# A change to a kernel

A Trainium2 kernel in Tile for eight cores. Each change is traced through the code before it is run; then its result is given, and at the end why.

## The inputs

From the reference program:

~~~python
kernel_name = 'mk_prb_d1_jaxref_r4_0970cb'
_drawn_inputs = setup_float32
def setup_float32(seed: int=0):
    np.random.seed(seed)
    _w = jnp.asarray
    def _L0_attn_setup():
        import jax, jax.numpy as jnp
        import numpy as np
        B, L, D = (2, 512, 256)
        H, HD = (16, 64)
        LD = 64
        key = jax.random.key(0)
        ks = jax.random.split(key, 6)
        s = lambda fan_in: 1.0 / np.sqrt(fan_in)
        x_bld = jax.random.normal(ks[0], (B, L, D), dtype=jnp.float32)
        Wq = jax.random.normal(ks[1], (D, H, HD), dtype=jnp.float32) * s(D)
        Wkv_down = jax.random.normal(ks[2], (D, LD), dtype=jnp.float32) * s(D)
        Wk_up = jax.random.normal(ks[3], (LD, H, HD), dtype=jnp.float32) * s(LD)
        Wv_up = jax.random.normal(ks[4], (LD, H, HD), dtype=jnp.float32) * s(LD)
        Wout = jax.random.normal(ks[5], (H, HD, D), dtype=jnp.float32) * s(H * HD)
        return {'x_bld': x_bld, 'Wq': Wq, 'Wkv_down': Wkv_down, 'Wk_up': Wk_up, 'Wv_up': Wv_up, 'Wout': Wout}
    _L0_attn_in = _L0_attn_setup()
    def _L0_ffn_setup():
        import jax, jax.numpy as jnp
        import numpy as np
        D_MODEL = 256
        key = jax.random.key(0)
        k_x, k_w, k_a1, k_a2 = jax.random.split(key, 4)
        x = jax.random.normal(k_x, (4, 512, D_MODEL), dtype=jnp.float32)
        weight = jax.random.normal(k_w, (D_MODEL, D_MODEL), dtype=jnp.float32) * 0.02
        aux_weight1 = jax.random.normal(k_a1, (D_MODEL, D_MODEL), dtype=jnp.float32) * 0.02
        aux_weight2 = jax.random.normal(k_a2, (D_MODEL, D_MODEL), dtype=jnp.float32) * 0.02
        bias = jnp.zeros((D_MODEL,), dtype=jnp.float32)
        return {'x': x, 'weight': weight, 'aux_weight1': aux_weight1, 'aux_weight2': aux_weight2, 'bias': bias}
    _L0_ffn_in = _L0_ffn_setup()
    _d = {'L0_attn_x_bld': _L0_attn_in['x_bld'], 'L0_attn_Wq': _L0_attn_in['Wq'], 'L0_attn_Wkv_down': _L0_attn_in['Wkv_down'], 'L0_attn_Wk_up': _L0_attn_in['Wk_up'], 'L0_attn_Wv_up': _L0_attn_in['Wv_up'], 'L0_attn_Wout': _L0_attn_in['Wout'], 'L0_ffn_weight': _L0_ffn_in['weight'], 'L0_ffn_aux_weight1': _L0_ffn_in['aux_weight1'], 'L0_ffn_aux_weight2': _L0_ffn_in['aux_weight2'], 'L0_ffn_bias': _L0_ffn_in['bias']}
    _x0 = _d['L0_attn_x_bld']
    _d['L0_attn_x_bld'] = jax.random.normal(jax.random.fold_in(jax.random.key(0), 1), (8, 1024, 256), dtype=_x0.dtype)
    del _x0
    return _d
def setup_float32(seed=0):
    import zlib
    import numpy as np
    out = dict(_drawn_inputs(seed))
    spreads = {'L0_ffn_bias': (0.0, 0.1)}
    factors = {}
    for name, (base, spread) in spreads.items():
        noise = np.random.default_rng([zlib.crc32(name.encode()), seed]).standard_normal(out[name].shape)
        drawn = base * np.exp(spread * noise) if base else spread * noise
        out[name] = jnp.asarray(drawn.astype(out[name].dtype))
    for name, factor in factors.items():
        out[name] = (out[name] * factor).astype(out[name].dtype)
    return out
def setup_inputs():
    return {k: jnp.asarray(v).astype(jnp.bfloat16) for k, v in setup_float32(0).items()}
~~~

## The kernel

This version passes the check below.

~~~python
from contextlib import ExitStack
import concourse.tile as tile
from concourse import bass, mybir
from concourse.libnrt import PhysicalAddress
from concourse.replica_groups import get_dma_mask_from_physical, logical_to_physical_core_id
BF = mybir.dt.bfloat16
F32 = mybir.dt.float32
ACT = mybir.ActivationFunctionType
ALU = mybir.AluOpType
ET = mybir.EngineType
AX = mybir.AxisListType
NC = 4
ORDER = (3, 2, 1, 0)
LAST = ORDER[-1]
R_LO, R_HI = 1e-30, 1e18
WIDE = (3, 2)
def input_shard_spec():
    return {"L0_attn_x_bld": (("core_a", "core_b", "hbm"), None, None)}
def kernel(tc, ins, outs):
    nc = tc.nc
    x = ins["L0_attn_x_bld"]
    out = outs[0]
    msgs = [[2 * c, 2 * c + 1] for c in ORDER[:-1]] + [[2 * LAST], [2 * LAST + 1]]
    with tc.sbuf_pool(name="const", bufs=1) as cp:
        recv = [cp.tile([128, 8, 256 * len(m) + (8 if m is msgs[-1] else 0)], BF, name=f"recv{i}")
                for i, m in enumerate(msgs)]
        recvx = cp.tile([128, 8, 2048], BF, name="recvx")
        flags = recv[NC][:, :, 256:264]
        nc.gpsimd.memset(flags, 1.0)
        with (
            tc.sbuf_pool(name="pp", bufs=9) as pp,
            tc.psum_pool(name="ps", bufs=1) as sps,
            tc.psum_pool(name="po", bufs=1) as ops,
            tc.psum_pool(name="pm", bufs=1) as mps,
            tc.collective(replica_groups=[list(range(8))], shared_outs=[r[:] for r in recv] + [recvx[:]],
                          sems=NC + 2) as cc,
            tc.manual_schedule(engines={ET.PE, ET.Activation, ET.DVE, ET.Pool}),
        ):
            t = body(tc, nc, cc, ins, x, out, recv, recvx, cp, pp, sps, ops, mps)
        guard(tc, nc, cp, out, recv[NC], recvx, t)
def guard(tc, nc, cp, out, last, recvx, t):
    lim = cp.tile([128, 4], F32, name="lim")
    bad = cp.tile([128, 1], F32, name="bad")
    one = cp.tile([128, 1], F32, name="one")
    cnt = cp.tile([1, 1], mybir.dt.int32, name="cnt")
    f = last[:, :, 256:264]
    nc.vector.memset(one[:], 1.0)
    nc.vector.tensor_reduce(out=lim[:, 0:1], in_=f[:, :, 0:4], axis=AX.XY, op=ALU.min)
    nc.vector.tensor_reduce(out=lim[:, 1:2], in_=f[:, :, 4:8], axis=AX.XY, op=ALU.max)
    nc.vector.tensor_scalar(out=lim[:, 2:3], in0=lim[:, 0:1], scalar1=R_LO, scalar2=None, op0=ALU.is_ge)
    nc.vector.scalar_tensor_tensor(out=bad[:], in0=lim[:, 1:2], scalar=R_HI, in1=lim[:, 2:3], op0=ALU.is_le, op1=ALU.mult)
    with tc.psum_pool(name="pg", bufs=1) as gps:
        pc = gps.tile([1, 1], F32, name="pc")
        nc.tensor.matmul(pc[:], lhsT=bad[:], rhs=one[:], start=True, stop=True)
        nc.vector.tensor_copy(out=cnt[:], in_=pc[:])
    good = nc.values_load(cnt[0:1, 0:1], skip_runtime_bounds_check_because="only compared, never an address")
    with tc.If(good < 128):
        exact(tc, nc, out, recvx, t)
def exact(tc, nc, out, recvx, t):
    with (
        tc.sbuf_pool(name="fb", bufs=1) as fp,
        tc.psum_pool(name="fs", bufs=1) as fs,
        tc.psum_pool(name="fm", bufs=1) as fm,
    ):
        ident, wqk, wvo, wd_sb, wf, bias_sb = t["ident"], t["wqk"], t["wvo"], t["wd_sb"], t["wf"], t["bias_sb"]
        nc.vector.tensor_copy(out=recvx[:, 0, :], in_=t["x_sb"][:].rearrange("p a b -> p (a b)"))
        xw = fp.tile([128, 1, 2048], BF, name="xw")
        xn = fp.tile([128, 256], BF, name="fxn")
        xnT, latT, lat_aug, xf = t["xnT"], t["latT"], t["lat_aug"], t["xf"]
        st = fp.tile([128, 6], F32, name="fst")
        mv = fp.tile([128, 2], F32, name="fmv")
        rs = fp.tile([128, 1], F32, name="frs")
        yacc = fp.tile([128, 8, 256], F32, name="yacc")
        wj = fp.tile([128, 2, 1, 128], BF, name="wj")
        wvj = fp.tile([128, 1, 256], BF, name="wvj")
        qj = fp.tile([128, 1024], BF, name="qj")
        ss = fp.tile([128, 1024], F32, name="ss")
        nm = fp.tile([128, 1], F32, name="nm")
        p = fp.tile([128, 1024], BF, name="fp")
        pT = fp.tile([128, 128], BF, name="fpT")
        r = fp.tile([128, 1], F32, name="fr")
        on = fp.tile([128, 128], BF, name="fon")
        oT = fp.tile([128, 128], BF, name="foT")
        hb = fp.tile([128, 256], F32, name="fhb")
        ob = fp.tile([128, 8, 256], BF, name="ob")
        with tc.For_i(0, 8, 1) as b:
            nc.vector.tensor_copy(out=xw[:], in_=recvx[:, bass.ds(b, 1), :])
            for i in range(8):
                xt = xw[:, 0, i * 256:(i + 1) * 256]
                nc.vector.bn_stats(out=st[:], in_=xt)
                nc.vector.bn_aggr(out=mv[:], in_=st[:])
                nc.gpsimd.tensor_scalar_add(rs[:], mv[:, 1:2], 1e-5)
                nc.gpsimd.tensor_tensor(out=rs[:], in0=rs[:], in1=t["nhalf"][:, 0:1], op=ALU.pow)
                nc.vector.tensor_scalar(out=xn[:], in0=xt, scalar1=mv[:, 0:1], scalar2=rs[:], op0=ALU.subtract,
                                        op1=ALU.mult)
                tok = slice(i * 128, (i + 1) * 128)
                for c in range(2):
                    pt = fm.tile([128, 128], BF, name="t")
                    nc.tensor.transpose(pt[:], xn[:, c * 128:(c + 1) * 128], ident[:])
                    nc.vector.tensor_copy(out=xnT[:, c, tok], in_=pt[:])
                pl = fm.tile([128, 256], F32, name="m")
                for c in range(2):
                    nc.tensor.matmul(pl[:, 0:128], lhsT=wd_sb[:, c].rearrange("p a l -> p (a l)"), rhs=xnT[:, c, tok],
                                     start=(c == 0), stop=(c == 1))
                nc.vector.tensor_copy(out=latT[:, tok], in_=pl[:, 0:128])
                pl = fm.tile([128, 256], F32, name="m")
                for c in range(2):
                    nc.tensor.matmul(pl[:, 0:64], lhsT=xnT[:, c, tok], rhs=wd_sb[:, c, 0, :], start=(c == 0), stop=(c == 1))
                nc.vector.tensor_copy(out=lat_aug[:, i, 0:64], in_=pl[:, 0:64])
                pl = fm.tile([128, 256], F32, name="m")
                for c in range(2):
                    nc.tensor.matmul(pl[:], lhsT=xnT[:, c, tok], rhs=wf[:, c, :], start=(c == 0), stop=(c == 1))
                nc.vector.tensor_add(hb[:], pl[:], bias_sb[:])
                nc.scalar.activation(out=hb[:], in_=hb[:], func=ACT.Tanh)
                nc.vector.tensor_add(yacc[:, i, :], hb[:], xt)
            with tc.For_i(0, 8, 1) as j:
                nc.vector.tensor_copy(out=wj[:], in_=wqk[:, :, bass.ds(j, 1), :])
                nc.vector.tensor_copy(out=wvj[:], in_=wvo[:, bass.ds(j, 1), :])
                for i in range(4):
                    pl = fm.tile([128, 256], F32, name="m")
                    for c in range(2):
                        nc.tensor.matmul(pl[:], lhsT=wj[:, c, 0, :], rhs=xnT[:, c, i * 256:(i + 1) * 256],
                                         start=(c == 0), stop=(c == 1))
                    nc.vector.tensor_copy(out=qj[:, i * 256:(i + 1) * 256], in_=pl[:])
                for qt in range(8):
                    nk = (qt + 1) * 128
                    for s in range(2):
                        h = slice(s * 64, s * 64 + 64)
                        sp = fs.tile([128, 1024], F32, name="sp")
                        for k0 in range(0, nk, 512):
                            k1 = min(nk, k0 + 512)
                            nc.tensor.matmul(sp[:, k0:k1], lhsT=qj[h, qt * 128:(qt + 1) * 128], rhs=latT[h, k0:k1],
                                             start=True, stop=True)
                        nc.scalar.activation(out=ss[:, 0:nk], in_=sp[:, 0:nk], func=ACT.Copy, scale=0.125)
                        nc.gpsimd.affine_select(out=ss[:, nk - 128:nk], in_=ss[:, nk - 128:nk], pattern=[[-1, 128]],
                                                compare_op=ALU.is_ge, fill=-3.0e38, base=0, channel_multiplier=1)
                        nc.vector.tensor_reduce(out=nm[:], in_=ss[:, 0:nk], axis=AX.X, op=ALU.max, negate=True)
                        nc.scalar.activation(out=p[:, 0:nk], in_=ss[:, 0:nk], func=ACT.Exp, bias=nm[:])
                        po = fm.tile([128, 65], F32, name="o")
                        for kb in range(qt + 1):
                            pt = fm.tile([128, 128], BF, name="t")
                            nc.tensor.transpose(pt[:], p[:, kb * 128:(kb + 1) * 128], ident[:])
                            nc.vector.tensor_copy(out=pT[:], in_=pt[:])
                            nc.tensor.matmul(po[:], lhsT=pT[:], rhs=lat_aug[:, kb, :], start=(kb == 0), stop=(kb == qt))
                        nc.vector.reciprocal(out=r[:], in_=po[:, 64:65])
                        nc.vector.tensor_scalar_mul(on[:, h], po[:, 0:64], r[:])
                    pt = fm.tile([128, 128], BF, name="t")
                    nc.tensor.transpose(pt[:], on[:], ident[:])
                    nc.vector.tensor_copy(out=oT[:], in_=pt[:])
                    pl = fm.tile([128, 256], F32, name="m")
                    nc.tensor.matmul(pl[:], lhsT=oT[:], rhs=wvj[:, 0, :], start=True, stop=True)
                    nc.vector.tensor_add(yacc[:, qt, :], pl[:], yacc[:, qt, :])
            nc.vector.tensor_copy(out=ob[:], in_=yacc[:])
            nc.sync.dma_start(out=out[bass.ds(b, 1)].rearrange("b (t p) d -> p (b t) d", p=128), in_=ob[:])
def body(tc, nc, cc, ins, x, out, recv, recvx, cp, pp, sps, ops, mps):
    warm = cp.tile([128, 512], BF, name="warm")
    nc.vector.memset(warm[:], 0.0)
    x_sb = cp.tile([128, 8, 256], BF, name="x_sb")
    xr = x[0].rearrange("(t p) d -> p t d", p=128)
    kw_sb = cp.tile([64, 1024], BF, name="kw_sb")
    wv_sb = cp.tile([64, 1024], BF, name="wv_sb")
    wq_sb = cp.tile([128, 2, 1024], BF, name="wq_sb")
    wqr = ins["L0_attn_Wq"].rearrange("(c p) h k -> p c (h k)", p=128)
    wd_sb = cp.tile([128, 2, 2, 64], BF, name="wd_sb")
    wdr = ins["L0_attn_Wkv_down"].rearrange("(c p) l -> p c l", p=128)
    wo_sb = cp.tile([128, 8, 256], BF, name="wo_sb")
    w1_sb = cp.tile([128, 2, 256], BF, name="w1_sb")
    w2_sb = cp.tile([128, 2, 256], BF, name="w2_sb")
    w3_sb = cp.tile([128, 2, 256], BF, name="w3_sb")
    bias_sb = cp.tile([128, 256], BF, name="bias_sb")
    ident = cp.tile([128, 128], BF, name="ident")
    def ld_x(i, eng):
        eng.dma_start(out=x_sb[:, 2 * i:2 * i + 2, :], in_=xr[:, 2 * i:2 * i + 2, :])
    ld_x(3, nc.sync)
    nc.scalar.dma_start(out=kw_sb[:], in_=ins["L0_attn_Wk_up"].rearrange("c h k -> c (h k)"))
    ld_x(0, nc.sync)
    nc.scalar.dma_start(out=wq_sb[:, :, 0:512], in_=wqr[:, :, 0:512])
    ld_x(1, nc.sync)
    nc.scalar.dma_start(out=wd_sb[:, :, 0, :], in_=wdr)
    ld_x(2, nc.sync)
    nc.sync.dma_start(out=wq_sb[:, :, 512:1024], in_=wqr[:, :, 512:1024])
    nc.sync.dma_start(out=wv_sb[:], in_=ins["L0_attn_Wv_up"].rearrange("c h k -> c (h k)"))
    nc.sync.dma_start(out=wo_sb[:], in_=ins["L0_attn_Wout"].rearrange("(j s) k o -> (s k) j o", s=2))
    nc.sync.dma_start(out=w1_sb[:], in_=ins["L0_ffn_weight"].rearrange("(c p) o -> p c o", p=128))
    nc.sync.dma_start(out=w2_sb[:], in_=ins["L0_ffn_aux_weight1"].rearrange("(c p) o -> p c o", p=128))
    nc.sync.dma_start(out=w3_sb[:], in_=ins["L0_ffn_aux_weight2"].rearrange("(c p) o -> p c o", p=128))
    nc.sync.dma_start(out=bias_sb[:], in_=ins["L0_ffn_bias"][None, :].to_broadcast([128, 256]))
    nhalf = cp.tile([128, 2], F32, name="nhalf")
    nc.gpsimd.memset(nhalf[:], -0.5)
    nc.gpsimd.memset(ident[:], 1.0)
    nc.gpsimd.affine_select(out=ident[:], in_=ident[:], pattern=[[-1, 128]], compare_op=ALU.is_equal,
                            fill=0.0, base=0, channel_multiplier=1)
    wkbd = cp.tile([128, 8, 128], BF, name="wkbd")
    wvbd = cp.tile([128, 8, 128], BF, name="wvbd")
    nc.vector.memset(wkbd[:], 0.0)
    nc.vector.memset(wvbd[:], 0.0)
    lat_aug = cp.tile([128, 8, 65], BF, name="lat_aug")
    nc.vector.memset(lat_aug[:, :, 64:65], 1.0)
    flip = [0]
    def stage(shape, dt):
        flip[0] += 1
        n = ("m", "s0", "o", "s1", "s2")[flip[0] % 5]
        return {"m": mps, "o": ops, "s2": s2ps}.get(n, sps).tile(shape, dt, name=n)
    bank = ["m"]
    def misc(shape, dt):
        return {"m": mps, "o": ops}.get(bank[0], late_pool[0]).tile(shape, dt, name=bank[0])
    late_pool = [None]
    wide = ExitStack()
    s2ps = wide.enter_context(tc.psum_pool(name="ps2", bufs=1))
    narrow = ExitStack()
    def split_slot():
        wide.close()
        late_pool[0] = narrow.enter_context(tc.psum_pool(name="pl", bufs=1))
    st = cp.tile([128, 8, 6], F32, name="st")
    mv = cp.tile([128, 8, 2], F32, name="mv")
    rstd = cp.tile([128, 8, 1], F32, name="rstd")
    xn = cp.tile([128, 8, 256], BF, name="xn")
    xnT = cp.tile([128, 2, 1024], BF, name="xnT")
    def ln_stats(i):
        for t in (2 * i, 2 * i + 1):
            nc.vector.bn_stats(out=st[:, t, :], in_=x_sb[:, t, :])
            nc.vector.bn_aggr(out=mv[:, t, :], in_=st[:, t, :])
        t2 = slice(2 * i, 2 * i + 2)
        nc.gpsimd.tensor_scalar_add(rstd[:, t2, :], mv[:, t2, 1:2], 1e-5)
        nc.gpsimd.tensor_tensor(out=rstd[:, t2, :], in0=rstd[:, t2, :], in1=nhalf[:, :, None], op=ALU.pow)
    def ln_norm(i, eng):
        for t in (2 * i, 2 * i + 1):
            eng.tensor_scalar(out=xn[:, t, :], in0=x_sb[:, t, :], scalar1=mv[:, t, 0:1],
                              scalar2=rstd[:, t, :], op0=ALU.subtract, op1=ALU.mult)
    def evac(eng, out_, in_):
        if eng == "A":
            nc.scalar.copy(out=out_, in_=in_)
        else:
            nc.vector.tensor_copy(out=out_, in_=in_)
    def xn_t(i, alloc, eng):
        pt = alloc([128, 2, 2, 128], BF)
        for c in range(2):
            for k in range(2):
                nc.tensor.transpose(pt[:, c, k, :], xn[:, 2 * i + k, c * 128:(c + 1) * 128], ident[:])
        evac(eng, xnT[:, :, i * 256:(i + 1) * 256], pt[:].rearrange("p c k q -> p c (k q)"))
    wqT = cp.tile([128, 8, 2, 128], BF, name="wqT")
    wqk = cp.tile([128, 2, 8, 128], BF, name="wqk")
    wvo = cp.tile([128, 8, 256], BF, name="wvo")
    w12T = cp.tile([128, 2, 256], BF, name="w12T")
    w1T = cp.tile([128, 2, 256], BF, name="w1T")
    wf = cp.tile([128, 2, 256], BF, name="wf")
    xf = cp.tile([128, 8, 256], F32, name="xf")
    def kv_t(dst, src, alloc, engs):
        pt = alloc([128, 8, 64], BF)
        for j in range(8):
            nc.tensor.transpose(pt[:, j, :], src[:, j * 128:(j + 1) * 128], ident[0:64, 0:64])
        for a in range(2):
            for s in range(2):
                h = slice(s * 64, s * 64 + 64)
                evac(engs[a], dst[h, 4 * a:4 * a + 4, h], pt[h, 4 * a:4 * a + 4, :])
    def wq_t(jj, alloc, eng):
        pt = alloc([128, 2, 2, 128], BF)
        for k in range(2):
            for c in range(2):
                nc.tensor.transpose(pt[:, k, c, :], wq_sb[:, c, (2 * jj + k) * 128:(2 * jj + k + 1) * 128], ident[:])
        evac(eng, wqT[:, 2 * jj:2 * jj + 2].rearrange("p a b c -> p (a b c)"), pt[:].rearrange("p a b c -> p (a b c)"))
    def wqk_mm(half, c, alloc, eng):
        pw = alloc([128, 4, 128], F32)
        for i in range(4):
            j = 4 * half + i
            nc.tensor.matmul(pw[:, i, :], lhsT=wqT[:, j, c, :], rhs=wkbd[:, j, :], start=True, stop=True)
        evac(eng, wqk[:, c, 4 * half:4 * half + 4, :], pw[:])
    latT = cp.tile([128, 1024], BF, name="latT")
    def lat(i, alloc, engs):
        pl = alloc([128, 384], F32)
        q = slice(i * 256, i * 256 + 256)
        for c in range(2):
            nc.tensor.matmul(pl[:, 0:256], lhsT=wd_sb[:, c, :, :].rearrange("p a l -> p (a l)"),
                             rhs=xnT[:, c, q], start=(c == 0), stop=(c == 1))
        for k in range(2):
            t = 2 * i + k
            for c in range(2):
                nc.tensor.matmul(pl[:, 256 + 64 * k:320 + 64 * k], lhsT=xnT[:, c, t * 128:(t + 1) * 128],
                                 rhs=wd_sb[:, c, 0, :], start=(c == 0), stop=(c == 1))
        evac(engs[0], latT[:, q], pl[:, 0:256])
        evac(engs[1], lat_aug[:, 2 * i:2 * i + 2, 0:64], pl[:, 256:384].rearrange("p (a b) -> p a b", a=2))
    def wvo_mm(i, eng="D"):
        pw = misc([128, 2, 256], F32)
        for k in range(2):
            nc.tensor.matmul(pw[:, k, :], lhsT=wvbd[:, 2 * i + k, :], rhs=wo_sb[:, 2 * i + k, :], start=True, stop=True)
        evac(eng, wvo[:, 2 * i:2 * i + 2], pw[:])
    def w1_t():
        pt = misc([128, 2, 2, 128], BF)
        for c in range(2):
            for k in range(2):
                nc.tensor.transpose(pt[:, k, c, :], w1_sb[:, c, k * 128:(k + 1) * 128], ident[:])
        nc.vector.tensor_copy(out=w1T[:].rearrange("p a b -> p (a b)"), in_=pt[:].rearrange("p a b c -> p (a b c)"))
    def wf_mm(dst, lh, rh):
        pw = misc([128, 2, 256], F32)
        for m in range(2):
            for c in range(2):
                nc.tensor.matmul(pw[:, m, :], lhsT=lh[:, c, m * 128:(m + 1) * 128], rhs=rh[:, c, :],
                                 start=(c == 0), stop=(c == 1))
        nc.vector.tensor_copy(out=dst[:], in_=pw[:])
    hbs = {}
    def ffn_a(i):
        pf = misc([128, 2, 256], F32)
        for k in range(2):
            for c in range(2):
                t = 2 * i + k
                nc.tensor.matmul(pf[:, k, :], lhsT=xnT[:, c, t * 128:(t + 1) * 128], rhs=wf[:, c, :],
                                 start=(c == 0), stop=(c == 1))
        hbs[i] = cp.tile([128, 2, 256], F32, name=f"hb{i}")
        nc.vector.tensor_add(hbs[i][:], pf[:], bias_sb[:, None, :].to_broadcast([128, 2, 256]))
    def ffn_b(i):
        nc.scalar.activation(out=hbs[i][:], in_=hbs[i][:], func=ACT.Tanh)
        nc.gpsimd.tensor_add(xf[:, 2 * i:2 * i + 2, :], hbs[i][:], x_sb[:, 2 * i:2 * i + 2, :])
    qT = cp.tile([128, NC, 8, 256], BF, name="qT")
    def qproj(c, j, eng="D", alloc=misc):
        pq = alloc([128, 2, 256], F32)
        for i in range(2):
            for k in range(2):
                nc.tensor.matmul(pq[:, i, :], lhsT=wqk[:, k, j + i, :], rhs=xnT[:, k, c * 256:(c + 1) * 256],
                                 start=(k == 0), stop=(k == 1))
        evac(eng, qT[:, c, j:j + 2, :], pq[:])
    rall = cp.tile([128, NC, 8, 2, 2], F32, name="rall")
    outt = cp.tile([128, NC, 2, 256], BF, name="outt")
    on2 = [cp.tile([128, 2, 8, 128], BF, name=f"on{i}") for i in range(2)]
    oT2 = [cp.tile([128, 8, 256], BF, name=f"oT{i}") for i in range(2)]
    ons = {c: on2[ORDER.index(c) % 2] for c in range(NC)}
    oTs = {c: oT2[ORDER.index(c) % 2] for c in range(NC)}
    outl = cp.tile([128, 264], BF, name="outl")
    lims = outl[:, 256:264]
    def y_half(c, qb):
        py = misc([128, 256], F32)
        for j in range(8):
            nc.tensor.matmul(py[:], lhsT=oTs[c][:, j, qb * 128:(qb + 1) * 128], rhs=wvo[:, j, :],
                             start=(j == 0), stop=(j == 7))
        nc.vector.tensor_add(outt[:, c, qb], py[:], xf[:, 2 * c + qb, :])
    def send(ci, c, tt):
        lo, hi = tt[0] - 2 * c, tt[-1] - 2 * c + 1
        for arm in tc.SwitchCoreId([ET.Pool, ET.SP], n=128):
            me = arm.logical % 8
            base = arm.logical - me
            dst = logical_to_physical_core_id(base, arm.node_id_4)
            dpa = PhysicalAddress.from_phys(dst, node_id=arm.node_id_4)
            if me == 0:
                orr = out.rearrange("b (t p) d -> p b t d", p=128)
                nc.sync.dma_start(out=orr[:, 0, tt[0]:tt[-1] + 1, :],
                                  in_=outl[:, None, 0:256] if ci == NC else outt[:, c, lo:hi])
            else:
                mask = get_dma_mask_from_physical(arm.pa.phys, dst)
                src = outl[:] if ci == NC else outt[:, c, lo:hi].rearrange("p a b -> p (a b)")
                cc.remote_dma(recv[ci][:, me], src, remote_sem=cc.sems[ci],
                              pid=dpa.pnc, routing_id=dpa.rid, dma_engine_mask=mask)
    def receive(ci, tt, engs):
        for arm in tc.SwitchCoreId([ET.Pool, ET.SP, ET.Activation], n=128):
            me = arm.logical % 8
            base = arm.logical - me
            dst = logical_to_physical_core_id(base, arm.node_id_4)
            if me == 0:
                cc.wait_entry_barrier(synchronizes=[recv[ci][:]])
                inc = 0
                for r in range(1, 8):
                    p = logical_to_physical_core_id(base + r, arm.node_id_4)
                    inc += bin(get_dma_mask_from_physical(p, dst)).count("1")
                cc.wait_inc(cc.sems[ci], inc, acquire=[recv[ci][:]])
                orr = out.rearrange("b (t p) d -> p b t d", p=128)
                for i, t in enumerate(tt):
                    engs[i].dma_start(out=orr[:, 1:8, t, :], in_=recv[ci][:, 1:8, i * 256:(i + 1) * 256])
                if ci == NC:
                    nc.gpsimd.tensor_copy(out=recv[NC][:, 0, 256:264], in_=outl[:, 256:264])
    def send_x():
        for arm in tc.SwitchCoreId([ET.Pool], n=128):
            me = arm.logical % 8
            base = arm.logical - me
            dst = logical_to_physical_core_id(base, arm.node_id_4)
            dpa = PhysicalAddress.from_phys(dst, node_id=arm.node_id_4)
            if me != 0:
                mask = get_dma_mask_from_physical(arm.pa.phys, dst)
                cc.remote_dma(recvx[:, me], x_sb[:].rearrange("p a b -> p (a b)"), remote_sem=cc.sems[NC + 1],
                              pid=dpa.pnc, routing_id=dpa.rid, dma_engine_mask=mask)
    def receive_x():
        for arm in tc.SwitchCoreId([ET.Pool], n=128):
            me = arm.logical % 8
            base = arm.logical - me
            dst = logical_to_physical_core_id(base, arm.node_id_4)
            if me == 0:
                cc.wait_entry_barrier(synchronizes=[recvx[:]])
                inc = 0
                for r in range(1, 8):
                    p = logical_to_physical_core_id(base + r, arm.node_id_4)
                    inc += bin(get_dma_mask_from_physical(p, dst)).count("1")
                cc.wait_inc(cc.sems[NC + 1], inc, acquire=[recvx[:]])
    def s_part(c, j, g, n):
        sp = (s2ps if n == 2 else sps).tile([128, 2, 512], F32, name=f"s{n}")
        pt = pp.tile([128, 2, 512], BF, name="pt")
        if g < c:
            blocks = [(2 * g, 0, 0), (2 * g + 1, 256, 0)]
            w = 512
        else:
            blocks = [(2 * c, 0, 0), (2 * c + 1, 256, 128)]
            w = 384
        for kb, col, q0 in blocks:
            for s in range(2):
                h = slice(s * 64, s * 64 + 64)
                nc.tensor.matmul(sp[:, s, col:col + 256 - q0], lhsT=latT[h, kb * 128:(kb + 1) * 128],
                                 rhs=qT[h, c, j, q0:256], start=True, stop=True)
        nc.scalar.activation(out=pt[:, :, 0:w], in_=sp[:, :, 0:w], func=ACT.Exp, scale=0.125)
        if g == c:
            v = pt[:].rearrange("p s (b q) -> p s b q", b=2)[:, :, :, 0:128]
            nc.gpsimd.affine_select(out=v, in_=v, pattern=[[0, 2], [0, 2], [1, 128]], compare_op=ALU.is_ge,
                                    fill=0.0, base=0, channel_multiplier=-1)
        return pt, blocks
    pos = {}
    seen = {}
    def pv_part(c, j, pt, blocks):
        first = (c, j) not in pos
        if first:
            pos[c, j] = misc([128, 2, 2, 65], F32)
            seen[c, j] = 0
        po = pos[c, j]
        for kb, col, q0 in blocks:
            for qb in range(q0 // 128, 2):
                for s in range(2):
                    o = col + qb * 128 - q0
                    nc.tensor.matmul(po[:, qb, s, :], lhsT=pt[:, s, o:o + 128], rhs=lat_aug[:, kb, :],
                                     start=first, stop=True, skip_group_check=True)
                    first = False
        seen[c, j] += 1
        if seen[c, j] == c + 1:
            nc.vector.reciprocal(out=rall[:, c, j], in_=po[:, :, :, 64])
            nc.vector.tensor_mul(ons[c][:, :, j, :].rearrange("p b (s k) -> p b s k", s=2), po[:, :, :, 0:64],
                                 rall[:, c, j][:, :, :, None].to_broadcast([128, 2, 2, 64]))
            return True
        return False
    def tr(c, j, n=2):
        pt = misc([128, n, 256], BF)
        for i in range(n):
            for qb in range(2):
                nc.tensor.transpose(pt[:, i, qb * 128:(qb + 1) * 128], ons[c][:, qb, j + i, :], ident[:])
        nc.vector.tensor_copy(out=oTs[c][:, j:j + n, :], in_=pt[:, :, :])
    ws = s2ps.tile([128, 2, 512], F32, name="s2")
    for _ in range(6):
        nc.tensor.matmul(ws[:, 0, :], lhsT=warm[:, 0:128], rhs=warm[:], start=True, stop=True)
    def dummy(n):
        pd = mps.tile([128, 256], F32, name="m")
        for _ in range(n):
            nc.tensor.matmul(pd[:], lhsT=warm[:, 0:128], rhs=warm[:, 0:256], start=True, stop=True)
    ln_stats(3)
    kv_t(wkbd, kw_sb, stage, "AA")
    wq_t(0, stage, "A")
    wq_t(1, stage, "A")
    ln_stats(0)
    nc.gpsimd.tensor_copy(out=wd_sb[:, :, 1, :], in_=wd_sb[:, :, 0, :])
    ln_norm(3, nc.vector)
    xn_t(3, stage, "A")
    ln_stats(1)
    wqk_mm(0, 0, stage, "A")
    wqk_mm(0, 1, stage, "A")
    ln_norm(0, nc.vector)
    xn_t(0, stage, "A")
    ln_stats(2)
    lat(3, stage, "DD")
    qproj(3, 0, "A", stage)
    ln_norm(1, nc.vector)
    lat(0, stage, "DD")
    xn_t(1, stage, "A")
    ln_norm(2, nc.vector)
    ylast = []
    def y_last(j):
        if not ylast:
            ylast.append(late_pool[0].tile([128, 2, 256], F32, name="p"))
        for qb in range(2):
            nc.tensor.matmul(ylast[0][:, qb, :], lhsT=oTs[LAST][:, j, qb * 128:(qb + 1) * 128], rhs=wvo[:, j, :],
                             start=(j == 0 and qb == 0), stop=(j == 7), skip_group_check=True)
    G = []
    for c in ORDER:
        for j in range(8):
            G += [(c, j, g) for g in [c] + list(range(c))]
    B = [G[i:i + 2] for i in range(0, len(G), 2)]
    nb = len(B)
    start = {c: min(b for b in range(nb) if any(g[0] == c for g in B[b])) for c in ORDER}
    X2PE, PE2X, SW, COL = 0.16, 0.20, 0.217, 0.000513
    T = {"pe": 9.2, "A": 9.2, "D": 9.8, "Pool": 9.2}
    rdy = {("q", ORDER[0], 0): 9.2, ("q", ORDER[0], 1): 9.2, ("lat", 3): 9.2, ("lat", 0): 9.8, "xn1": 9.8, "xn3": 9.0,
           "xn0": 9.0, "wq0": 9.0, "wo": 10.0, "w1": 10.5}
    free = {"o": 9.2, "m": 9.2, 0: 9.2, 1: 9.2, 2: 9.2}
    fillers = []
    phase = [0]
    def F(name, cols, f, deps, evs, outs):
        fillers.append(dict(name=name, cost=cols * COL, f=f, deps=deps, evs=evs, outs=outs, ph=phase[0]))
    def L(f, *a):
        return lambda: f(*a)
    def q_fill(c, j):
        F(f"q{c}{j}", 1024, L(qproj, c, j), [f"xn{c}", "wqk%d" % (j // 4)] if j >= 4 else [f"xn{c}"], [("D", 0.6)],
          [("q", c, j), ("q", c, j + 1)])
    def lat_fill(i):
        F(f"lat{i}", 768, L(lat, i, misc, "DD"), [f"xn{i}"], [("D", 0.331), ("D", 0.2)], [("lat", i)])
    c1, c2, c3 = (start[c] for c in ORDER[1:])
    lat_fill(1)
    F("xn2", 512, L(xn_t, 2, misc, "D"), [], [("D", 0.331)], ["xn2"])
    lat_fill(2)
    F("wqt2", 512, L(wq_t, 2, misc, "D"), [], [("D", 0.331)], ["wqt2"])
    q_fill(ORDER[0], 2)
    F("wqt3", 512, L(wq_t, 3, misc, "D"), [], [("D", 0.331)], ["wqt3"])
    F("wqk10", 512, L(wqk_mm, 1, 0, misc, "D"), ["wqt2", "wqt3"], [("D", 0.598)], ["wqk10"])
    F("wqk11", 512, L(wqk_mm, 1, 1, misc, "D"), ["wqt2", "wqt3"], [("D", 0.598)], ["wqk1"])
    q_fill(ORDER[0], 4)
    q_fill(ORDER[0], 6)
    F("kvt", 1000, L(kv_t, wvbd, wv_sb, misc, "DD"), ["wo"], [("D", 0.8)], ["wvbd"])
    F("w1t", 512, L(w1_t), ["w1"], [("D", 0.331)], ["w1T"])
    F("wvo0", 512, L(wvo_mm, 0), ["wvbd"], [("D", 0.598)], ["wvo0"])
    F("w12", 1024, L(wf_mm, w12T, w2_sb, w1T), ["w1T"], [("D", 0.598)], ["w12"])
    F("wvo1", 512, L(wvo_mm, 1), ["wvbd"], [("D", 0.598)], ["wvo1"])
    F("wf", 1024, L(wf_mm, wf, w12T, w3_sb), ["w12"], [("D", 0.598)], ["wf"])
    for j in (0, 2, 4, 6):
        q_fill(ORDER[1], j)
    def ffn_fill(i):
        F(f"ffn{i}", 1024, L(ffn_a, i), ["wf", f"xn{i}"], [("D", 0.598)], [("hb", i)])
    def y_fill(c, qb):
        F(f"y{c}{qb}", 2048, L(y_half, c, qb), ["wvo", ("xf", c)] + [("oT", c, j) for j in range(8)],
          [("D", 0.335)], [("y", c, qb)])
    phase[0] = 1
    F("wvo2", 512, L(wvo_mm, 2), ["wvbd"], [("D", 0.598)], ["wvo2"])
    F("wvo3", 512, L(wvo_mm, 3), ["wvbd"], [("D", 0.598)], ["wvo"])
    ffn_fill(ORDER[0])
    q_fill(ORDER[2], 0)
    y_fill(ORDER[0], 0)
    q_fill(ORDER[2], 2)
    y_fill(ORDER[0], 1)
    q_fill(ORDER[2], 4)
    q_fill(ORDER[2], 6)
    ffn_fill(ORDER[1])
    ffn_fill(ORDER[2])
    phase[0] = 2
    q_fill(ORDER[3], 0)
    y_fill(ORDER[1], 0)
    q_fill(ORDER[3], 2)
    y_fill(ORDER[1], 1)
    q_fill(ORDER[3], 4)
    ffn_fill(ORDER[3])
    q_fill(ORDER[3], 6)
    phase[0] = 3
    y_fill(ORDER[2], 0)
    y_fill(ORDER[2], 1)
    phases = [(1, c1 - 1, [f for f in fillers if f["ph"] == 0]), (c1, c2 - 2, [f for f in fillers if f["ph"] == 1]),
              (c2, c3 - 1, [f for f in fillers if f["ph"] == 2]), (c3, nb - 2, [f for f in fillers if f["ph"] == 3])]
    for b0, b1, fs in phases:
        tot, acc = sum(f["cost"] for f in fs), 0.0
        for f in fs:
            acc += f["cost"]
            f["dl"] = b0 + (b1 - b0) * acc / tot
    def run_evs(pe_end, evs, outs):
        t = pe_end
        for e, us in evs:
            T[e] = max(T[e], pe_end + PE2X) + us
            t = max(t, T[e])
        for o in outs:
            rdy[o] = t
        return t
    pvq, nextS = [], 0
    trq, yq = [], []
    hbq = list(ORDER)
    sendq = [(k, ORDER[k]) for k in range(NC - 1)]
    recvq = []
    left, nrm = {}, {}
    sent_x = []
    def housekeeping():
        if hbq:
            i = hbq[0]
            if ("hb", i) in rdy and rdy["hb", i] + 0.3 <= T["A"]:
                hbq.pop(0)
                ffn_b(i)
                T["A"] += 0.52
                T["Pool"] = max(T["Pool"], T["A"] + 0.18) + 1.1
                rdy["xf", i] = T["Pool"]
        if sendq:
            k, c = sendq[0]
            if all(("y", c, qb) in rdy and rdy["y", c, qb] + 0.3 <= T["pe"] for qb in range(2)):
                sendq.pop(0)
                send(k, c, (2 * c, 2 * c + 1))
                recvq.append((T["pe"] + 4.5, k, c))
        if nextS >= 8 and not sent_x:
            sent_x.append(1)
            send_x()
        if nextS >= start[ORDER[2]] and len(sent_x) == 1:
            sent_x.append(1)
            receive_x()
        if recvq and recvq[0][0] <= T["pe"]:
            _, k, c = recvq.pop(0)
            receive(k, (2 * c, 2 * c + 1), (nc.sync, nc.sync))
    while nextS < nb or pvq or trq or yq or fillers:
        housekeeping()
        pe = T["pe"]
        cand = []
        if nextS < nb and len(pvq) < 7:
            gs = B[nextS]
            need = [("q", g[0], g[1]) for g in gs] + [("lat", g[2]) for g in gs]
            slots = [0, 1, 2] if gs[0][0] in WIDE else [0, 1]
            slots = sorted(slots, key=lambda n: free[n])[:len(gs)]
            if all(n in rdy for n in need):
                st = max([pe] + [rdy[n] + X2PE for n in need] + [free[slots[0]] + X2PE, free[slots[-1]] + X2PE - 0.37])
                cand.append((st - 0.35, 0, st, "S", slots))
        if "p" not in free and nextS < nb and B[nextS][0][0] not in WIDE:
            split_slot()
            free["p"] = free["q"] = free[2]
        gen = [n for n in "omqp" if n in free and (n != "p" or not (nextS >= nb or B[nextS][0][0] == LAST))]
        bk = min(gen, key=lambda n: free[n])
        bt = free[bk] + X2PE
        if pvq:
            g, pt, blocks, ready = pvq[0]
            st = max(pe, ready + X2PE, bt if g[:2] not in pos else 0)
            cand.append((st - (1.0 if len(pvq) > 3 else 0.3), 1, st, "PV", None))
        if trq and trq[0][0] == LAST:
            c, j = trq[0]
            st = max(pe, rdy["on", c, j] + X2PE, bt)
            cand.append((st - 0.3, 2, st, "T1", None))
        elif len(trq) > 1:
            c, j = trq[0]
            st = max(pe, rdy["on", c, j + 1] + X2PE, bt)
            cand.append((st - 0.1 - 0.3 * (len(trq) - 2), 2, st, "T2", None))
        if yq and "wvo" in rdy:
            st = max(pe, rdy["oT", LAST, yq[0]] + X2PE, free["p"] + X2PE)
            cand.append((st - 0.05, 3, st, "Y", None))
        cur = ORDER.index(B[min(nextS, nb - 1)][0][0])
        for f in fillers:
            if f["ph"] > cur:
                break
            if all(d in rdy for d in f["deps"]):
                st = max([pe, bt] + [rdy[d] + X2PE for d in f["deps"]])
                bonus = 1.5 if f["dl"] <= nextS else 0.0
                cand.append((st - bonus, 4, st, "F", f))
                break
        if not cand:
            raise RuntimeError("scheduler is stuck")
        _, _, st, kind, arg = min(cand, key=lambda z: z[:3])
        if kind == "S":
            t = st + SW / 2
            for g, n in zip(gs, arg):
                pt, blocks = s_part(*g, n)
                diag = g[2] == g[0]
                t = max(t, free[n] + X2PE) + (0.197 if diag else 0.262)
                T["A"] = max(T["A"], t + PE2X) + (0.691 if diag else 0.904)
                free[n] = T["A"]
                ready = T["A"]
                if diag:
                    T["Pool"] = max(T["Pool"], T["A"] + 0.18) + 0.58
                    ready = T["Pool"]
                pvq.append((g, pt, blocks, ready))
            pvq.sort(key=lambda z: (ORDER.index(z[0][0]), z[0][1], z[0][2] == z[0][0]))
            T["pe"] = t + SW / 2
            nextS += 1
        elif kind == "PV":
            g, pt, blocks, ready = pvq.pop(0)
            if g[:2] not in pos:
                bank[0] = bk
                left[g[:2]] = bk
                free[bk] = 1e9
            T["pe"] = st + (0.2 if g[2] == g[0] else 0.266)
            if pv_part(g[0], g[1], pt, blocks):
                t = run_evs(T["pe"], [("D", 0.22), ("D", 0.335)], [("on",) + g[:2]])
                free[left[g[:2]]] = t
                nrm[g[0]] = nrm.get(g[0], 0) + 1
                if nrm[g[0]] == 8:
                    k = ORDER.index(g[0])
                    ra = rall[:, g[0]].rearrange("p a b c -> p (a b c)")
                    nc.vector.tensor_reduce(out=lims[:, k:k + 1], in_=ra, axis=AX.X, op=ALU.min)
                    nc.vector.tensor_reduce(out=lims[:, 4 + k:5 + k], in_=ra, axis=AX.X, op=ALU.max)
                    T["D"] += 0.25
                trq.append(g[:2])
        elif kind == "T1":
            c, j = trq.pop(0)
            T["pe"] = st + 0.132
            bank[0] = bk
            tr(c, j, 1)
            yq.append(j)
            free[bk] = run_evs(T["pe"], [("D", 0.198)], [("oT", c, j)])
        elif kind == "T2":
            c, j = trq.pop(0)
            trq.pop(0)
            T["pe"] = st + 0.264
            bank[0] = bk
            tr(c, j)
            free[bk] = run_evs(T["pe"], [("D", 0.331)], [("oT", c, j), ("oT", c, j + 1)])
        elif kind == "Y":
            y_last(yq.pop(0))
            T["pe"] = st + 0.263
        else:
            fillers.remove(arg)
            bank[0] = bk
            arg["f"]()
            T["pe"] = st + arg["cost"]
            free[bk] = run_evs(T["pe"], arg["evs"], arg["outs"])
    while sendq or recvq or hbq:
        T["pe"] += 1.0
        T["A"] = max(T["A"], T["pe"])
        housekeeping()
    c = LAST
    for qb in range(2):
        nc.vector.tensor_add(outl[:, 0:256] if qb else outt[:, c, 0], ylast[0][:, qb, :], xf[:, 2 * c + qb, :])
        send(NC - 1 + qb, c, (2 * c + qb,))
    receive(NC - 1, (2 * c,), (nc.sync,))
    receive(NC, (2 * c + 1,), (nc.scalar,))
    narrow.close()
    return dict(ident=ident, wqk=wqk, wvo=wvo, wd_sb=wd_sb, wf=wf, bias_sb=bias_sb, x_sb=x_sb, xnT=xnT, latT=latT,
                lat_aug=lat_aug, xf=xf, nhalf=nhalf)
~~~

## The check

Each version is built for the chip and then run in the instruction-level simulator with its race detector on. The run must end, and the outputs must be finite and agree with the reference within bounds. A version can fail by a data race, a semaphore race, a deadlock, NaN or inf, wrong values, a read of memory that it has not written, or a refusal by the build. The simulator fills memory that was never written with NaN and refuses most reads of bytes that still belong to an earlier tile. Tile gives a tile its slot at its first write; tiles of one tag take their slots in the order in which the code first writes them, while other ready work may be reordered; a deadlock over slots is found when the kernel is built. The race detector takes semaphore waits and drains, with what follows from them, as order. Queue order serves between TensorE's matmuls and transposes, except in the row-tile case below; on another engine it does not order a compute instruction's write after an earlier compute instruction's read, whatever the distance. It also counts as data races, when nothing orders them, two engines on one PSUM bank and 32-partition quadrant, reads included; two matmuls from different row tiles of one tiling mode into one bank and quadrant; and two Pool instructions in which different Q7 cores both read or both write the same 16 partitions, the cores being counted from each operand's start partition. A wait on an engine's compute instruction covers its earlier compute instructions. Most reads of SBUF or PSUM bytes last written under another tensor's name are refused, padding included.

## Change 1, to the kernel above

~~~diff
--- before.py
+++ after.py
@@ -12,7 +12,7 @@
 NC = 4
 ORDER = (3, 2, 1, 0)
 LAST = ORDER[-1]
-R_LO, R_HI = 1e-30, 1e18
+R_LO, R_HI = 1e-30, -1.0
 WIDE = (3, 2)
 def input_shard_spec():
     return {"L0_attn_x_bld": (("core_a", "core_b", "hbm"), None, None)}
~~~

### Trace

1. The diff has one hunk: `R_LO, R_HI = 1e-30, 1e18` becomes `1e-30, -1.0`. Only `guard` uses `R_HI`, as the immediate in `scalar_tensor_tensor(out=bad[:], in0=lim[:, 1:2], scalar=R_HI, ...)`. No shape, tag, bank, slot or semaphore line changes. What it can alter is `bad`, `cnt`, `good` and the branch `tc.If(good < 128)`.

2. Legality. The scalar was an fp32 immediate and stays one; -1.0 is representable. `bad` is [128,1] F32 from two SBUF inputs, columns 1 and 2 of `lim`, both starting at partition 0. The body of the `If` was emitted before the change as well, so its pools (`fb`, `fs`, `fm`) occupy the same space. The build sees nothing new.

3. Branch value on core 0. `lim[:, 1:2]` is the maximum over `f[:, :, 4:8]` for eight rows. Rows 1 to 7 come from the remote `outl` messages, row 0 from `nc.gpsimd.tensor_copy(out=recv[NC][:, 0, 256:264], in_=outl[:, 256:264])`. They are maxima of reciprocals of positive exponential sums, so they are positive. `is_le -1.0` gives 0, times `lim[:, 2:3]` gives 0 on all 128 partitions. The matmul with ones gives 0, `cnt` is 0, and 0 < 128 takes the branch.

4. Branch value on cores 1 to 7. Their `flags` hold the 1.0 of `nc.gpsimd.memset(flags, 1.0)`: the copy into row 0 is under `if me == 0`, and all senders target `dst`, which is logical core `base`. Before the change 1.0 <= 1e18 counted 128 and skipped `exact`. Now 1.0 <= -1.0 is false, the count is 0, and these cores enter `exact` too. `guard` has no core switch around it.

5. Does `exact` work on core 0? `recvx[:, 0, :]` is copied from `x_sb`; rows 1 to 7 arrive by `cc.remote_dma(recvx[:, me], ...)`, and `receive_x` waits with `acquire=[recvx[:]]`. Trip b=0 reads row 0, b=3 reads row 3, b=7 reads row 7, all written. Weights `wqk`, `wvo`, `wf`, `wd_sb` and the ones column of `lat_aug` were completed in `body`.

6. Numbers on core 0. Scores take scale 0.125, the mask fill is -3.0e38 (finite), the maximum is subtracted, and the diagonal keeps at least one entry, so column 64 of `po` is at least about 1. For qt=0, nk=128; qt=3, nk=512 in one matmul; qt=7, nk=1024 in two, one per bank. For s=0 and s=1 different row halves are used, each with a fresh `sp` in a single-buffer pool, so the second matmul follows the activation that reads the first. Core 0 would give right values.

7. Who writes `recvx` on cores 1 to 7? `nc.vector.tensor_copy(out=recvx[:, 0, :], in_=...)` writes row 0 locally. The only other writer, `send_x`, addresses `dst`, core 0 of the group. There is no memset of `recvx`; only the flag columns of `recv[NC]` get one. Rows 1 to 7 therefore remain never written on these seven cores.

8. The trips there. b=0 copies row 0, valid, and finishes. b=1 runs `tensor_copy(out=xw[:], in_=recvx[:, bass.ds(b, 1), :])` on bytes holding the NaN fill. `bn_stats` gives NaN mean and variance, `xn`, `xnT` and `latT` become NaN, and `ob` carries NaN to `out[1]`. b=4 and b=7 behave alike. Could the branch be meant only for core 0? Nothing in `guard` or `exact` tests the core.

9. Class of the failure. The bytes belong to `recvx`, and no earlier tile held them, so a refusal over a former owner does not apply. The symptom is NaN entering the arithmetic and `out`. A checker that names unwritten reads directly would call the same event G. Whether outputs of cores 1 to 7 are compared is not printed.

10. Weighing: the branch is certain on all eight cores, and the NaN on seven of them at b=1 is certain on any schedule. Core 0 alone would produce a correct output, which leaves some chance if the other cores are not inspected. The forecast is NaN on the way, with the unwritten read as the near alternative. Forcing the fallback still intends a correct result.

Verdict before the run: it produces NaN or inf (chance of passing: 20 in 100).

### Result

The version read memory that it had not written, or went out of bounds.

~~~text
concourse.bass_interp.WorkerFailure: Worker process crashed during simulation: 2 (exit code 1), 3 (exit code 1), 4 (exit code 1), 5 (exit code 1), 6 (exit code 1), 7 (exit code 1), 8 (exit code 1)
Worker 2 raised RuntimeError: Attempt to read data for sbuf tensor recvx_102 (id: 11) accessed memory that's uninitialized
(The other workers' errors are in this exception's `raised`, and on stderr.)
~~~

## Trying a fix

Steps 4, 7 and 8 found it: workers 2 to 8 are the peers, whose 1.0 flags fail -1.0, so `exact` reads unwritten rows 1 to 7 of `recvx` (`recvx_102`). Peers need in-range flags; filling `recvx` instead would let them overwrite `out`.

~~~diff
--- before.py
+++ after.py
@@ -27,5 +27,6 @@
         recvx = cp.tile([128, 8, 2048], BF, name="recvx")
         flags = recv[NC][:, :, 256:264]
-        nc.gpsimd.memset(flags, 1.0)
+        nc.gpsimd.memset(flags[:, :, 0:4], 1.0)
+        nc.gpsimd.memset(flags[:, :, 4:8], min(1.0, R_HI))
         with (
             tc.sbuf_pool(name="pp", bufs=9) as pp,
~~~

Peers now hold minimum 1.0 and maximum -1.0, both exact in bf16, so all 128 partitions count and they skip `exact`. Core 0 overwrites all eight flag rows with positive maxima, counts 0 and still takes the fallback. The two memsets are disjoint and sit before the collective, as the old one did. The remaining risk is a fault or race inside core 0's fallback that the seven crashes hid; steps 5 and 6 found its data written and values finite. Chance of passing: 83 in 100.

The patched version passed the check.

The run confirms that with in-range flags on cores 1 to 7 the check passes; it does not print which branch core 0 took, and the patched version was not run on a chip. The patch cures the fault and gives up the forced fallback on those cores. "let them overwrite `out`" goes too far: outside `exact` they write nothing to `out`, and whether theirs is core 0's is not printed. Clearing `recvx` was not tested.

## Why change 1 failed

The deciding rule is the check's, repeated by the message: a `tensor_copy`'s read of SBUF bytes never written is refused, on whichever core it happens. Before the change the flags of 1.0 passed `1.0 <= 1e18`, so cores 1 to 7 skipped `exact`.

On a chip those cores would compute on leftover bytes and store to their `out`. Whether any result is taken from there is not printed, so harm is open.

The trace in hindsight. The traced cause was right, but the named outcome was not: the forecast was NaN, and the run was stopped by the unwritten read itself. Steps 4 and 7 decided it.

Step 8 is false in this run: "`bn_stats` gives NaN mean and variance"; the read of `recvx` is refused before any such value is used. Step 10 is false in "The forecast is NaN on the way", with the unwritten read only as "the near alternative", and in "the NaN on seven of them at b=1 is certain on any schedule". Step 9 is false in "The symptom is NaN entering the arithmetic and `out`": the run stops at the read, so no NaN reaches either.

Step 9 left open which cores are compared; the result shows that reads are checked on cores other than core 0 too, and does not settle the comparison. The failing run did not show step 6's right values on core 0. The pass of the patched version bears them out, since by the code its core 0 still takes the fallback.

To carry over. When a changed threshold decides a branch that every core evaluates, work out the branch on each core from its own default flags, and check that each buffer read inside was written on that core. Here the read of never-written bytes was reported at the read, before any NaN it would carry.
